# A change to a kernel

A Trainium2 kernel in raw Bass. Each change is traced through the code before it is run; then its result is given, and at the end why.

## The kernel

This version passes the check below. Parts that the changes do not touch are left out, as marked.

~~~python
from contextlib import ExitStack
import concourse.bass as bass
from concourse import mybir
F32 = mybir.dt.float32
I32 = mybir.dt.int32
BF16 = mybir.dt.bfloat16
ALU = mybir.AluOpType
ACT = mybir.ActivationFunctionType
AX = mybir.AxisListType
P = 128
NEG = -9.0e15
EPS = 1e-5
# ... lines 13 to 19 left out
SORTED = 48
TIES = 24
OPEN = 256
def scope(nc, ctx):
    def sb(name, shape, dt=F32):
        return ctx.enter_context(nc.sbuf_tensor(name, shape, dt))
    def ps(name, shape, dt=F32):
        return ctx.enter_context(nc.psum_tensor(name, shape, dt))
    def sem(name):
        return ctx.enter_context(nc.semaphore(name))
# ... lines 30 to 50 left out
def while_over(eng, flag, least, times, body):
# ... lines 52 to 54 left out
    with eng.If(eng.snap(flag) > least):
        with eng.Fori(0, side):
            with eng.If(eng.snap(flag) > least):
                with eng.Fori(0, side):
                    with eng.If(eng.snap(flag) > least):
                        with eng.Fori(0, side):
                            with eng.If(eng.snap(flag) > least):
                                body()
# ... lines 63 to 69 stand in the diff
        self.width = width
        self.scalars = sb("scalars", [P, len(self.NAMES), 2])
# ... lines 72 to 92 left out
    def one(self, name, k):
        return self.scalars[:, self.NAMES.index(name), k:k + 1]
# ... lines 95 to 101 left out
    def sort_tops(self, eng, n_seg):
        def tops(k):
            return self.cand[k][:, 0:n_seg, :].rearrange("p a b -> p (a b)")
# ... lines 105 to 117 left out
        eng.tensor_copy(self.both("whole"), self.both("total"))
    def solve_sorted(self, eng):
        both, one = self.both, self.one
        last, tau = self.sorted[:, :, SORTED - 1], self.sorted[:, :, SORTED]
        tops = [self.sorted[:, k, 0:SORTED] for k in range(2)]
# ... lines 123 to 148 left out
        both, one = self.both, self.one
# ... lines 150 to 157 left out
        step = FIRST_STEP
# ... lines 159 to 213 left out
        both = self.both
# ... lines 215 to 244 left out
        eng.tensor_scalar(both("scale"), both(strict), 2.0 ** -24, 1.0 - 2.0 ** -24, ALU.mult, ALU.add)
# ... lines 246 to 252 left out
        def one(name):
            return self.one(name, k)
# ... lines 255 to 274 left out
        step = FIRST_STEP
# ... lines 276 to 319 left out
        eng.tensor_scalar(one("scale"), one("strict"), 2.0 ** -24, 1.0 - 2.0 ** -24, ALU.mult, ALU.add)
# ... lines 321 to 349 left out
        eng.match_replace(out=self.work[:, :], in_to_replace=self.hits[:, 8 * n:8 * n + 8], in_values=src,
                          imm_value=BIG_E)
    def drop_ties(self, eng):
        eng.match_replace(out=self.work[:, ::-1], in_to_replace=self.drops[:, :], in_values=self.work[:, ::-1],
                          imm_value=-1.0)
# ... lines 355 to 358 left out
    def select(self, eng, k, e_pad, kind, flag, regs, both_ways):
        def another():
            self.another_round(eng, k, e_pad[:, 0:self.width])
            spread_flags(eng, [self.round])
            load_flag(eng, self.round, flag, regs)
        def more_ties():
# ... lines 365 to 372 left out
            load_flag(eng, self.round, flag, regs)
        def divide():
            if both_ways:
                self.find_drops(eng, k)
            self.find_ties(eng, k)
            self.mark_ties(eng, 0, e_pad)
# ... lines 379 to 385 stand in the diff
                self.mark_ties(eng, 0, e_pad)
            eng.drain()
            if both_ways:
                self.drop_ties(eng)
            with eng.If(eng.snap(flag) > 1):
# ... lines 391 to 412 left out
def layer0(nc, d, dims, H, ident):
    N, NP, T = dims
    PAIRS = T // 2
    CH = 512
    SEGS = [-(-NP // g) for g in SEG]
    NC = -(-NP // CH)
# ... lines 419 to 424 stand in the diff
        sb, ps, sem = scope(nc, ctx)
        qT = sb("qT", [DA, NP])
        kT = sb("kT", [P, NP])
        XT = sb("XT", [P, NP])
        XR = [sb(f"XR{i}", [P, T, P + 1]) for i in range(3)]
        adj = [sb(f"adj{i}", [P, NP]) for i in range(2)]
        e = [[sb(f"e{b}{k}", [P, NP + 8]) for k in range(2)] for b in range(2)]
# ... lines 432 to 439 stand in the diff
        W3T = sb("W3T", [P, DA])
# ... lines 441 to 450 stand in the diff
        accA = ps("accA", [P, P])
        xz = ps("xz", [P, 4, P])
        xt, zp = xz[:, 0:2, :], xz[:, 2:4, :]
# ... lines 454 to 456 left out
        adj_loaded = [sem(f"l0_adj_loaded{i}") for i in range(2)]
        adj_free = sem("l0_adj_free")
# ... lines 459 to 462 left out
        e_ready = sem("l0_e_ready")
        flags_ready, flagT_ready = sem("l0_flags_ready"), sem("l0_flagT_ready")
# ... lines 465 to 478 stand in the diff
        def seq(step, p, slot):
            return (p + step * PAIRS) * 2 + slot
        def over_pairs(eng, pair, tail=1):
            with eng.Fori(0, (PAIRS - tail) // 2) as pp:
                pair(pp * 2, 0, tail)
# ... lines 484 to 489 stand in the diff
            @block.sync
            def _(eng):
                eng.dma_start(XR[0][:, :, 0:P], d["x_rows"]).then_inc(loaded, 16)
                eng.dma_start(H[:, :, :], d["x_rows"]).then_inc(loaded, 16)
                eng.dma_start(XT[:, :], d["x_t"]).then_inc(loaded, 16)
                eng.dma_start(W1T[:, :], d["W1T"]).then_inc(loaded, 16)
                eng.dma_start(W2T[:, :], d["W2T"]).then_inc(loaded, 16)
# ... lines 497 to 511 stand in the diff
                eng.drain()
                eng.affine_select(out=ident[:, :], in_=ident[:, :], compare_op=ALU.not_equal, fill=1.0,
                                  base=0, pattern=[[-1, P]], channel_multiplier=1)
                eng.drain()
                eng.sem_inc(consts, 1)
                eng.wait_ge(loaded, 16 * N_LOADS)
                for step in range(2):
                    eng.wait_ge(lg_free, 2 + step * STEP_CH + PROJ)
                    def give_q(p, k):
                        eng.wait_ge(qs_free, seq(step, p, k) + 1)
# ... lines 522 to 564 stand in the diff
                eng.sem_inc(qs_free, 2)
                eng.sem_inc(wT_free, 2)
                eng.wait_ge(loaded, 16 * N_LOADS)
# ... lines 568 to 574 stand in the diff
                        eng.wait_ge(lg_free, n + 1)
                        eng.matmul(lg[n % 2][0:DA, 0:rhs.shape[1]], lhsT, rhs, start=True, stop=True)\
                           .then_inc(lg_ready, 1)
                    def logits(p, k):
                        eng.wait_ge(qs_ready, seq(step, p, k) + 1)
                        for c in range(NC):
                            n = chunk(step, p, k, c)
                            bank = chunk(step, 0, k, c) % 2
                            sl = cols(c, N)
                            eng.wait_ge(lg_free, n + 1)
                            eng.matmul(lg[bank][:, 0:sl.stop - sl.start], qs[k][:, :], kT[:, sl],
# ... lines 586 to 611 stand in the diff
                        def turn(c):
                            sl = cols(c)
                            for j in range(sl.start // P, sl.stop // P):
                                o = j * P - sl.start
                                mm = eng.transpose(tr[(k * NC + c) % 2][:, o:o + P],
                                                   e[b][k][:, j * P:(j + 1) * P], ident[:, :])
                            mm.then_inc(tr_ready, 1)
                        turn(0)
                        for c in range(NC):
# ... lines 621 to 623 left out
                            if c == 0:
                                eng.wait_ge(rowA_ready, t + 1)
                            sl = cols(c)
                            for j in range(sl.start // P, sl.stop // P):
                                o = j * P - sl.start
                                mm = eng.matmul(accA[:, :], wT[(k * NC + c) % 2][:, o:o + P], xa[:, j, 0:P],
                                                start=(j == 0), stop=(j == T - 1))
                            if c == NC - 1:
                                mm.then_inc(accA_ready, 1)
                                eng.drain()
                                eng.sem_inc(wT_free, 1)
# ... lines 635 to 667 stand in the diff
                        eng.wait_ge(lg_free, 2 + step * STEP_CH + c + 1)
                        project(1, W2T[:, :], h1[:, cols(c)], c)
                    for c in range(NC):
                        project(2, W3T[:, :], XT[:, cols(c)], c)
                    eng.wait_ge(lg_free, 2 + step * STEP_CH + PROJ)
                    for p in range(2):
                        logits(p, 0)
# ... lines 675 to 686 stand in the diff
                        eng.wait_ge(lg_ready, n + 1)
                        sl = cols(c)
                        eng.activation(dst[:, sl], lg[n % 2][0:DA, 0:sl.stop - sl.start], ACT.Copy)\
                           .then_inc(lg_free, 1)
                    def copy_logits(p, b, k):
                        for c in range(NC):
                            sl = cols(c, N)
                            eng.wait_ge(lg_ready, chunk(step, p, k, c) + 1)
                            eng.activation(e[b][k][:, sl], lg[chunk(step, 0, k, c) % 2][:, 0:sl.stop - sl.start],
                                           ACT.Copy).then_inc(lg_free, 1)
                    def exps(p, b, k):
                        eng.wait_ge(negmax_ready, seq(step, p, k) + 1)
                        eng.activation(e[b][k][:, 0:N], e[b][k][:, 0:N], ACT.Exp, bias=negmax[k],
                                       accum_out=total[k])
                    def exp_tops(p):
                        eng.wait_ge(tops_ready, turn_of(step, p) + 1)
                        for k in range(2):
                            tops = (find.sorted[:, k, :] if step == 0 else
                                    find.cand[k][:, 0:SEGS[1], :].rearrange("p a b -> p (a b)"))
# ... lines 706 to 717 stand in the diff
                            sl = cols(c)
                            n = t * NC + c
                            eng.wait_ge(tr_ready, n + 1)
                            eng.wait_ge(wT_free, n + 1)
                            eng.activation(wT[(k * NC + c) % 2][:, 0:sl.stop - sl.start],
# ... lines 723 to 759 stand in the diff
                            project(which, dst, c)
                    for k in range(2):
                        copy_logits(0, 0, k)
                    for k in range(2):
                        exps(0, 0, k)
# ... lines 765 to 771 stand in the diff
                kinds = [eng.alloc_register(f"tile_flag{k}") for k in range(2)]
# ... lines 773 to 776 left out
                find.set_constants(eng)
# ... lines 778 to 780 left out
                eng.sem_inc(zeroed, 1)
                for step in range(2):
                    def tops(p, b, k):
                        eng.wait_ge(lg_free, 2 + chunk(step, p, k, NC - 1) + 1)
                        eng.memset(gate[:, :], 0.0)
                        segment_tops(eng, e[b][k][:, 0:N], N, find.cand[k], SEG[step])
                        eng.drain()
                        eng.tensor_reduce(rowmax[k], find.cand[k][:, 0:SEGS[step], 0], AX.X, ALU.max)
                        eng.drain()
                        eng.tensor_scalar(negmax[k], rowmax[k], -1.0, None, ALU.mult).then_inc(negmax_ready, 1)
                    def give_tops():
# ... lines 792 to 794 left out
                        eng.sem_inc(tops_ready, 1)
                    def search(p):
                        eng.wait_ge(e_ready, turn_of(step, p) + 1)
                        eng.memset(gate[:, :], 0.0)
                        if step == 0:
                            find.solve_sorted(eng)
                        else:
                            find.solve_halving(eng, SEGS[1])
                        eng.sem_inc(flags_ready, 1)
                    def read_flags(p):
                        eng.wait_ge(flagT_ready, turn_of(step, p) + 1)
                        eng.tensor_reduce(find.flag_int[:, :], flagT[:, :, :], AX.X, ALU.max)
                        eng.drain()
                        for k in range(2):
                            eng.reg_load(kinds[k], find.flag_int[0:1, k:k + 1])
# ... lines 810 to 850 stand in the diff
    eng.tensor_reduce(stat[:, :], x[:, :, :], AX.X, ALU.add)
# ... lines 852 to 860 left out
    eng.tensor_scalar(stat[:, :], stat[:, :], 1.0 / P, EPS, ALU.mult, ALU.add).then_inc(var_ready, 1)
# ... lines 862 to 870 left out
def normalize(nc, d, dims, H):
    N, NP, T = dims
    with ExitStack() as ctx:
        sb, ps, sem = scope(nc, ctx)
# ... lines 875 to 903 left out
def graph_sums(nc, d, dims, H, ident, diag, epm, negs):
    N, NP, T = dims
    HEADS = 3
    BUFS = 4
    with ExitStack() as ctx:
        sb, ps, sem = scope(nc, ctx)
# ... lines 910 to 912 left out
        adj = [sb(f"g_adj{i}", [P, NP]) for i in range(BUFS)]
# ... lines 914 to 917 left out
        WT = sb("gat_WT_s", [P, HEADS, P])
        av = sb("gat_a_s", [P, HEADS, 2])
        V = sb("V", [P, 3, HEADS])
# ... lines 921 to 933 left out
        adj_loaded = [sem(f"g_adj_loaded{i}") for i in range(BUFS)]
        adj_free = sem("g_adj_free")
# ... lines 936 to 943 left out
        NC = -(-T // 4)
# ... lines 945 to 950 left out
        with nc.Block() as block:
            @block.sync
            def _(eng):
                eng.dma_start(WT[:, :, :], d["gat_WT"]).then_inc(loaded, 16)
                eng.dma_start(av[:, :, :], d["gat_a"]).then_inc(loaded, 16)
                def load(r, q):
                    t = r * BUFS + q
                    eng.wait_ge(adj_free, t + 1)
                    eng.dma_start(adj[q][:, :], d["adjT"][bass.ds(t * P, P), :]).then_inc(adj_loaded[q], 16)
# ... lines 960 to 964 left out
            def _(eng):
                eng.sem_inc(adj_free, BUFS)
                eng.sem_inc(mask_free, 2)
                for c in range(NC):
                    if c >= 2:
                        eng.wait_ge(hT_ready, c - 1)
                    for j in range(4 * c, min(4 * c + 4, T)):
                        mm = eng.transpose(tp[c % 2][:, (j % 4) * P:(j % 4 + 1) * P], H[:, j, :], ident[:, :])
                    mm.then_inc(hT_turned, 1)
                eng.wait_ge(loaded, 32)
                for h in range(HEADS):
                    mm = eng.matmul(vp[:, h, :], WT[:, h, :], av[:, h, :], start=True, stop=True)
                mm.then_inc(v_summed, 1)
                eng.wait_ge(hT_ready, NC)
                eng.wait_ge(v_ready, 1)
                for j in range(T):
                    mm = eng.matmul(yp[:, j, :], hT[:, j * P:(j + 1) * P], V[:, :, :].rearrange("p a b -> p (a b)"),
                                    start=True, stop=True)
                mm.then_inc(y_summed, 1)
                eng.wait_ge(y_ready, 1)
                eng.wait_ge(ones_ready, 1)
                def tile(r, q):
# ... lines 987 to 989 left out
                    for j in range(T):
                        mm = eng.matmul(sp[k], H[:, j, :], adj[q][:, j * P:(j + 1) * P],
                                        start=(j == 0), stop=(j == T - 1))
                    mm.then_inc(adj_free, 1)
# ... lines 994 to 1001 left out
                    eng.sem_inc(sums_ready, 1)
                    eng.sem_inc(mask_free, 1)
                over_tiles(eng, tile)
            @block.scalar
            def _(eng):
                eng.sem_inc(sums_copied, 2)
                for c in range(NC):
                    n = min(512, NP - c * 512)
                    eng.wait_ge(hT_turned, c + 1)
                    eng.activation(hT[:, c * 512:c * 512 + n], tp[c % 2][:, 0:n], ACT.Copy).then_inc(hT_ready, 1)
                def copy_sums(r, q):
# ... lines 1013 to 1018 left out
                    eng.sem_inc(sums_copied, 1)
                over_tiles(eng, copy_sums)
            @block.vector
            def _(eng):
                eng.memset(ones[:, :], 1.0).then_inc(ones_ready, 1)
                eng.wait_ge(v_summed, 1)
                for part in range(3):
                    mm = eng.tensor_copy(V[:, part, :], vp[:, :, part % 2])
                mm.then_inc(v_ready, 1)
# ... lines 1028 to 1061 left out
def attention(nc, d, dims, H, ident, epm, negs):
    N, NP, T = dims
    HEADS = 3
    PAIRS = T // 2
    NC = -(-NP // 512)
    PER_PAIR = 2 * HEADS * NC
    BANKS = 6
    RING = 6
    LEAD = BANKS - 1
    order = [(k, h) for k in range(2) for h in range(HEADS)]
    with ExitStack() as ctx:
        sb, ps, sem = scope(nc, ctx)
        EB = sb("EB", [P, 2 * HEADS, NP])
        adj = [sb(f"a_adj{i}", [P, NP]) for i in range(2)]
        adjT = sb("a_adjT", [P, NP])
# ... lines 1077 to 1079 left out
        W = sb("gat_W_s", [P, HEADS, P])
# ... lines 1081 to 1083 left out
        negmax = [sb(f"a_negmax{i}", [P, 1]) for i in range(HEADS)]
        den = [sb(f"a_den{i}", [P, 1]) for i in range(HEADS)]
        inv = [sb(f"a_inv{i}", [P, 1]) for i in range(HEADS)]
        rows = sb("a_rows", [P, P])
# ... lines 1088 to 1096 left out
        adj_loaded = [sem(f"a_adj_loaded{i}") for i in range(2)]
# ... lines 1098 to 1102 left out
        inv_ready = sem("a_inv_ready")
# ... lines 1104 to 1118 left out
        def seq(p, n):
            return p * 2 * HEADS + n
        def chunk(p, g):
            return p * PER_PAIR + g
        def over_pairs(eng, pair):
            pair(0, True, False)
            with eng.Fori(1, PAIRS - 1) as p:
                pair(p, False, False)
            pair(PAIRS - 1, False, True)
# ... lines 1128 to 1194 left out
                def turn_rows(p, n):
                    q = seq(p, n)
                    eng.wait_ge(rows_ready, q + 1)
                    if order[n][1] == 0:
                        eng.wait_ge(sup_copied, p * 2 + order[n][0])
                    eng.wait_ge(rowsT_ready, q)
                    eng.transpose(rt, rows[:, :], ident[:, :]).then_inc(rt_ready, 1)
# ... lines 1202 to 1211 left out
                def pair(p, first, last):
                    for g in range(PER_PAIR):
                        n, c = g // NC, g % NC
                        if g + LEAD < PER_PAIR or not last:
                            turn(p, g + LEAD, first and g + LEAD < PER_PAIR, c == 0 and not (first and g == 0))
                        before = None if first and n == 0 else (p, n - 1) if n else (p - 1, len(order) - 1)
                        if before is not None and c == 3:
                            turn_rows(*before)
                        if before is not None and c == NC - 1:
                            project(*before)
                        eng.wait_ge(pT_ready, chunk(p, g) + 1)
                        if c == 0 and before is not None:
                            eng.wait_ge(rows_ready, seq(p, n))
                        for j in blocks(c):
                            mm = eng.matmul(acc[:, :], pT[g % RING][:, (j % 4) * P:(j % 4 + 1) * P],
                                            H[:, j, :], start=(j == 0), stop=(j == T - 1))
                        mm.then_inc(acc_ready if c == NC - 1 else pT_free, 1)
# ... lines 1229 to 1249 left out
                def copy_rows(p, n):
                    eng.wait_ge(acc_ready, seq(p, n) + 1)
                    eng.wait_ge(inv_ready, seq(p, n) + 1)
                    eng.activation(rows[:, :], acc[:, :], ACT.Copy, scale=inv[order[n][1]][:, :])\
                       .then_inc(rows_ready, 1)
# ... lines 1255 to 1267 left out
                def pair(p, first, last):
                    for n in range(len(order)):
                        before = None if first and n == 0 else (p, n - 1) if n else (p - 1, len(order) - 1)
                        if before is not None:
                            copy_rows(*before)
                        if n + 2 < len(order) or not last:
                            exp(p, n + 2)
                        if before is not None:
                            copy_turned(*before)
# ... lines 1277 to 1347 left out
                def pair(p, first, last):
                    for n in range(len(order)):
                        if n + 2 < len(order) or not last:
                            logits(p, n + 2, first and n == 0)
                        inverse(p, n)
                        weigh(p, n, first)
# ... lines 1354 to 1356 left out
def gates_and_output(nc, d, dims, H, ident, diag):
    N, NP, T = dims
    PAIRS = T // 2
    G = 4
    with ExitStack() as ctx:
        sb, ps, sem = scope(nc, ctx)
# ... lines 1363 to 1397 left out
        with nc.Block() as block:
# ... lines 1399 to 1430 left out
            def _(eng):
                eng.wait_ge(loaded, 16 * 12)
                eng.wait_ge(ones_ready, 1)
                def sums(p, b):
# ... lines 1435 to 1438 left out
                    RZ, NN = slice(0, 2 * P), slice(2 * P, 3 * P)
# ... lines 1440 to 1508 left out
def program(nc, d, dims):
    N, NP, T = dims
    with ExitStack() as ctx:
        sb, ps, sem = scope(nc, ctx)
        H = sb("H", [P, T, P])
        ident = sb("ident", [P, P])
# ... lines 1515 to 1522 left out
def kernel(x, adj, L0_gnn_W1, L0_gnn_W2, L0_gnn_W3, L0_gnn_U1, L0_gnn_U2, L0_gnn_ln_g, L0_gnn_ln_b,
# ... lines 1524 to 1529 left out
    N, D = x.shape
    T = -(-N // P)
    T += T % 2
    NP = T * P
    rows = np.concatenate([x] + [x[-1:]] * (NP - N), axis=0)
# ... lines 1535 to 1561 left out
~~~

## The check

Each version is built for the chip and then run in the instruction-level simulator with its race detector on. The run must end, and the outputs must be finite and agree with the reference within bounds. A version can fail by a data race, a semaphore race, a deadlock, NaN or inf, wrong values, a read of memory that it has not written, or a refusal by the build. The simulator fills memory that was never written with NaN and refuses most reads of bytes that still belong to an earlier tile.

## Change 1, to the kernel above

~~~diff
--- before.py
+++ after.py
@@ -63,7 +63,7 @@
 class Search:
     NAMES = ("total", "whole", "theta", "value", "tau", "lo", "cut", "cut_eff", "cut_kept", "above", "best", "left",
              "over", "up", "known", "reaches", "covers", "partial", "short", "strict", "backward", "cut_dropped", "scale", "levels", "shut", "mass_hi", "rowmax",
-             "negmax", "inv_sum", "inv_kept0", "inv_kept1", "kept",
+             "negmax", "inv_kept0", "inv_kept1", "kept",
              "r_above0", "r_theta", "r_below", "r_was", "r_stays", "r_moves", "r_tau", "r_hi", "r_value", "r_bound",
              "r_above", "r_known", "r_up", "r_mass")
     def __init__(self, sb, width):
@@ -379,7 +379,9 @@
             eng.reg_mov(flag, kind)
             with eng.If(eng.snap(kind) > OPEN - 1):
                 eng.drain()
-                another()
+                with eng.Fori(0, 2):
+                    with eng.If(eng.snap(flag) > OPEN - 1):
+                        another()
                 while_over(eng, flag, OPEN - 1, self.width // 8, another)
                 eng.drain()
                 self.find_ties(eng, k)
@@ -419,6 +421,8 @@
     DA = d["W2T"].shape[0]
     PROJ = 3 * NC
     STEP_CH = PROJ + T * NC
+    UNITS = 2 * PAIRS
+    TURN = PAIRS // 2
     def cols(c, end=NP):
         return slice(c * CH, min((c + 1) * CH, end))
     with ExitStack() as ctx:
@@ -432,8 +436,8 @@
         wT = [sb(f"wT{i}", [P, CH]) for i in range(2)]
         find = Search(sb, NP)
         h1 = find.work[0:DA, 0:NP]
-        rowmax, negmax, inv_sum, total, kept = (
-            [find.one(n, k) for k in range(2)] for n in ("rowmax", "negmax", "inv_sum", "total", "kept"))
+        rowmax, negmax, total, kept = (
+            [find.one(n, k) for k in range(2)] for n in ("rowmax", "negmax", "total", "kept"))
         inv_kept = [[find.one(f"inv_kept{b}", k) for k in range(2)] for b in range(2)]
         W1T = sb("W1T", [P, DA])
         W2T = sb("W2T", [DA, DA])
@@ -441,10 +445,11 @@
         UT = sb("UT", [P, 2, 2, P])
         qs = [sb(f"qs{i}", [P, P]) for i in range(2)]
         gate = sb("gate", [P, 1])
-        rawR = [sb(f"rawR{i}", [P, P + 1]) for i in range(2)]
-        rowR = [sb(f"rowR{i}", [P, P]) for i in range(2)]
-        rowA = [sb(f"rowA{i}", [P, P]) for i in range(2)]
-        xTR, xTA, zs = sb("xTR", [P, 2, P]), sb("xTA", [P, 2, P]), sb("zs", [P, 2, P])
+        inv_sums = sb("inv_sums", [P, T])
+        rawR = [[sb(f"rawR{s}{k}", [P, P + 1]) for k in range(2)] for s in range(2)]
+        rowA = [sb(f"rowA{k}", [P, P]) for k in range(2)]
+        xT = sb("xT", [P, 2, P])
+        zsR, zsA = sb("zsR", [P, 2, P]), sb("zsA", [P, 2, P])
         lg = [ps(f"lg{i}", [P, CH]) for i in range(2)]
         tr = [ps(f"tr{i}", [P, CH]) for i in range(2)]
         accR = ps("accR", [P, P + 1])
@@ -465,14 +470,16 @@
         w_ready = sem("l0_w_ready")
         tr_ready = sem("l0_tr_ready")
         wT_ready, wT_free = sem("l0_wT_ready"), sem("l0_wT_free")
-        accR_ready, rawR_ready = sem("l0_accR_ready"), sem("l0_rawR_ready")
-        sum_ready, inv_ready = sem("l0_sum_ready"), sem("l0_inv_ready")
-        rowR_ready = sem("l0_rowR_ready")
-        xtR_ready, xTR_ready = sem("l0_xtR_ready"), sem("l0_xTR_ready")
         accA_ready, rowA_ready = sem("l0_accA_ready"), sem("l0_rowA_ready")
         xtA_ready, xTA_ready = sem("l0_xtA_ready"), sem("l0_xTA_ready")
-        z_ready, zs_ready = sem("l0_z_ready"), sem("l0_zs_ready")
-        added = sem("l0_added")
+        zA_ready, zsA_ready = sem("l0_zA_ready"), sem("l0_zsA_ready")
+        addedA = sem("l0_addedA")
+        accR_ready, accR_read = sem("l0_accR_ready"), sem("l0_accR_read")
+        inv_ready, rowR_ready = sem("l0_inv_ready"), sem("l0_rowR_ready")
+        hop_done = sem("l0_hop_done")
+        xtR_ready, xTR_ready = sem("l0_xtR_ready"), sem("l0_xTR_ready")
+        zR_ready, zsR_ready = sem("l0_zR_ready"), sem("l0_zsR_ready")
+        addedR = sem("l0_addedR")
         N_LOADS = 8
         def turn_of(step, p):
             return p + step * PAIRS
@@ -484,6 +491,24 @@
                 pair(pp * 2 + 1, 1, tail)
             for p in range((PAIRS - tail) // 2 * 2, PAIRS):
                 pair(p, p % 2, PAIRS - 1 - p)
+        def units_of(p, hop):
+            if hop == 0:
+                return [(p * 2 + 1, 1), (p * 2 + 2, 0)]
+            if hop == 1:
+                return [(p * 2, 0), (p * 2 + 1, 1)]
+            return [(PAIRS, 1)]
+        def over_pairs_with_rows(eng, pair):
+            with eng.Fori(0, TURN // 2) as pp:
+                pair(pp * 2, 0, 3, 0)
+                pair(pp * 2 + 1, 1, 3, 0)
+            pair(TURN, TURN % 2, 3, 2)
+            with eng.Fori(0, (PAIRS - TURN - 3) // 2) as pp:
+                pair(pp * 2 + TURN + 1, (TURN + 1) % 2, 3, 1)
+                pair(pp * 2 + TURN + 2, TURN % 2, 3, 1)
+            for p in range(TURN + 1 + (PAIRS - TURN - 3) // 2 * 2, PAIRS):
+                pair(p, p % 2, PAIRS - 1 - p, 1)
+        def hop_of(hop):
+            return 0 if hop == 0 else 1
         def chunk(step, p, slot, c):
             return step * STEP_CH + PROJ + (p * 2 + slot) * NC + c
         with nc.Block() as block:
@@ -497,15 +522,16 @@
                 eng.dma_start(W3T[:, :], d["W3T"]).then_inc(loaded, 16)
                 eng.dma_start(UT[:, 0, :, :], d["U1T"]).then_inc(loaded, 16)
                 eng.dma_start(UT[:, 1, :, :], d["U2T"]).then_inc(loaded, 16)
-                for step in range(2):
-                    with eng.Fori(0, PAIRS) as p:
+                for hop in range(2):
+                    with eng.Fori(0, PAIRS) as q:
                         for k in range(2):
-                            eng.wait_ge(adj_free, seq(step, p, k) + 1)
-                            eng.dma_start(adj[k][:, :], d["adjT"][bass.ds((p * 2 + k) * P, P), :]).then_inc(adj_loaded[k], 16)
-                eng.wait_ge(added, 2 * PAIRS + 1)
+                            eng.wait_ge(adj_free, seq(hop, q, k) + 1)
+                            eng.dma_start(adj[k][:, :], d["adjT"][bass.ds((q * 2 + k) * P, P), :]).then_inc(adj_loaded[k], 16)
+                eng.wait_ge(addedA, 2 * PAIRS)
+                eng.wait_ge(addedR, UNITS)
             @block.gpsimd
             def _(eng):
-                eng.sem_inc(added, 1)
+                eng.sem_inc(hop_done, 2)
                 eng.memset(ident[:, :], 0.0)
                 for k in range(3):
                     eng.memset(XR[k][:, :, P:P + 1], 1.0)
@@ -522,43 +548,57 @@
                         eng.tensor_copy(qs[k][0:DA, :], qT[:, bass.ds((p * 2 + k) * P, P)])
                         eng.drain()
                         eng.sem_inc(qs_ready, 1)
-                    def add_self(p, k):
-                        src = XR[0] if step == 0 else XR[2]
-                        eng.wait_ge(rawR_ready, seq(step, p, k) + 2)
-                        eng.tensor_tensor(rawR[k][:, :], rawR[k][:, :], src[:, bass.ds(p * 2 + k, 1), :]
-                                          .rearrange("p a n -> p (a n)"), ALU.add)
-                        eng.drain()
-                        eng.sem_inc(sum_ready, 1)
-                    def give_rows(p, k):
-                        eng.wait_ge(inv_ready, seq(step, p, k) + 1)
-                        eng.tensor_tensor(rowR[k][:, :], rawR[k][:, 0:P], inv_sum[k].to_broadcast([P, P]), ALU.mult)
-                        eng.drain()
-                        eng.sem_inc(rowR_ready, 1)
-                        if step == 0:
-                            eng.tensor_copy(XR[2][:, bass.ds(p * 2 + k, 1), 0:P], rowR[k][:, :].unsqueeze(1))
                     def give_attended(p):
                         if step == 0:
                             eng.wait_ge(xTA_ready, turn_of(step, p) + 1)
                             for k in range(2):
                                 eng.tensor_copy(XR[1][:, bass.ds(p * 2 + k, 1), 0:P], rowA[k][:, :].unsqueeze(1))
-                            eng.tensor_copy(XT[:, bass.ds(p * 2 * P, 2 * P)], xTA[:, :, :].rearrange("p a n -> p (a n)"))
-                        eng.wait_ge(zs_ready, turn_of(step, p) + 2)
-                        eng.tensor_tensor(H[:, bass.ds(p * 2, 2), :], H[:, bass.ds(p * 2, 2), :], zs[:, :, :], ALU.add)
-                        eng.drain()
-                        eng.sem_inc(added, 1)
+                            eng.tensor_copy(XT[:, bass.ds(p * 2 * P, 2 * P)], xT[:, :, :].rearrange("p a n -> p (a n)"))
+                        eng.wait_ge(zsA_ready, turn_of(step, p) + 2)
+                        eng.tensor_tensor(H[:, bass.ds(p * 2, 2), :], H[:, bass.ds(p * 2, 2), :], zsA[:, :, :], ALU.add)
+                        eng.drain()
+                        eng.sem_inc(addedA, 1)
+                    def scale_rows(u, s):
+                        eng.wait_ge(inv_ready, u + 1)
+                        for k in range(2):
+                            eng.tensor_tensor(rawR[s][k][:, 0:P], rawR[s][k][:, 0:P],
+                                              inv_sums[:, bass.ds(u * 2 + k, 1)].to_broadcast([P, P]), ALU.mult)
+                        eng.drain()
+                        eng.sem_inc(rowR_ready, 2)
+                        for k in range(2):
+                            eng.tensor_copy(XR[2][:, bass.ds(u * 2 + k, 1), 0:P], rawR[s][k][:, 0:P].unsqueeze(1))
+                        eng.drain()
+                        eng.sem_inc(hop_done, 1)
+                    def add_rows(u, hop):
+                        q = u - hop * PAIRS
+                        eng.wait_ge(zsR_ready, u + 1)
+                        eng.tensor_tensor(H[:, bass.ds(q * 2, 2), :], H[:, bass.ds(q * 2, 2), :], zsR[:, :, :], ALU.add)
+                        eng.drain()
+                        eng.sem_inc(addedR, 1)
                     def pair(p, b, rest):
-                        add_self(p, 0)
-                        add_self(p, 1)
                         if rest >= 2:
                             give_q(p + 2, 0)
                             give_q(p + 2, 1)
-                        give_rows(p, 0)
-                        give_rows(p, 1)
+                        give_attended(p)
+                    def pair_with_rows(p, b, rest, hop):
+                        if rest >= 2:
+                            give_q(p + 2, 0)
+                            give_q(p + 2, 1)
+                        if hop == 0:
+                            for u, s in units_of(p, hop):
+                                scale_rows(u, s)
+                        for u, s in units_of(p, hop):
+                            add_rows(u, hop_of(hop))
                         give_attended(p)
                     for p in range(2):
                         give_q(p, 0)
                         give_q(p, 1)
-                    over_pairs(eng, pair, tail=3)
+                    if step == 0:
+                        over_pairs(eng, pair, tail=3)
+                    else:
+                        scale_rows(0, 0)
+                        add_rows(0, 0)
+                        over_pairs_with_rows(eng, pair_with_rows)
             @block.tensor
             def _(eng):
                 eng.sem_inc(adj_free, 2)
@@ -568,7 +608,6 @@
                 eng.wait_ge(consts, 1)
                 eng.wait_ge(zeroed, 1)
                 for step in range(2):
-                    xf = XR[0] if step == 0 else XR[2]
                     xa = XR[0] if step == 0 else XR[1]
                     def project(which, lhsT, rhs, c):
                         n = step * STEP_CH + which * NC + c
@@ -586,26 +625,35 @@
                                        start=True, stop=True).then_inc(lg_ready, 1)
                         eng.drain()
                         eng.sem_inc(qs_free, 1)
-                    def rows(p, k):
-                        eng.wait_ge(adj_loaded[k], (p + step * PAIRS + 1) * 16)
-                        eng.wait_ge(rawR_ready, seq(step, p, k) + 1)
-                        for j in range(T):
-                            mm = eng.matmul(accR[:, :], adj[k][:, j * P:(j + 1) * P], xf[:, j, :],
-                                            start=(j == 0), stop=(j == T - 1))
-                        mm.then_inc(accR_ready, 1)
-                        eng.drain()
-                        eng.sem_inc(adj_free, 1)
+                    def rows(u, hop):
+                        xf = XR[0] if hop == 0 else XR[2]
+                        for k in range(2):
+                            eng.wait_ge(adj_loaded[k], (u + 1) * 16)
+                            eng.wait_ge(accR_read, u * 2 + k + 1)
+                            eng.matmul(accR[:, :], ident[:, :],
+                                       xf[:, bass.ds((u - hop * PAIRS) * 2 + k, 1), :].rearrange("p a n -> p (a n)"),
+                                       start=True, stop=False)
+                            for j in range(T):
+                                mm = eng.matmul(accR[:, :], adj[k][:, j * P:(j + 1) * P], xf[:, j, :],
+                                                start=False, stop=(j == T - 1))
+                            mm.then_inc(accR_ready, 1)
+                            eng.drain()
+                            eng.sem_inc(adj_free, 1)
+                    def turn_rows(u, s):
+                        eng.wait_ge(rowR_ready, u * 2 + 2)
+                        for k in range(2):
+                            mm = eng.transpose(xt[:, k, :], rawR[s][k][:, 0:P], ident[:, :])
+                        mm.then_inc(xtR_ready, 1)
+                    def update_rows(u, hop):
+                        eng.wait_ge(xTR_ready, u + 1)
+                        for k in range(2):
+                            mm = eng.matmul(zp[:, k, :], xT[:, k, :], UT[:, 0, hop, :], start=True, stop=True)
+                        mm.then_inc(zR_ready, 1)
                     def turn_flags(p):
                         eng.wait_ge(flags_ready, turn_of(step, p) + 1)
                         for k in range(2):
                             mm = eng.transpose(flagT[:, k, :], find.flags[:, k:k + 1], ident[:, :])
                         mm.then_inc(flagT_ready, 1)
-                    def turn_rows(p):
-                        eng.wait_ge(rowR_ready, seq(step, p, 1) + 1)
-                        eng.wait_ge(zs_ready, turn_of(step, p) + 1)
-                        for k in range(2):
-                            mm = eng.transpose(xt[:, k, :], rowR[k][:, :], ident[:, :])
-                        mm.then_inc(xtR_ready, 1)
                     def attend(p, b, k):
                         t = seq(step, p, k)
                         eng.wait_ge(w_ready, t + 1)
@@ -635,33 +683,49 @@
                             else:
                                 mm.then_inc(wT_free, 1)
                     def turn_attended(p):
-                        eng.wait_ge(xTR_ready, turn_of(step, p) + 1)
                         eng.wait_ge(rowA_ready, seq(step, p, 1) + 2)
+                        eng.wait_ge(zsA_ready, turn_of(step, p) + 1)
                         for k in range(2):
                             mm = eng.transpose(xt[:, k, :], rowA[k][:, :], ident[:, :])
                         mm.then_inc(xtA_ready, 1)
                     def update(p):
                         eng.wait_ge(xTA_ready, turn_of(step, p) + 1)
                         for k in range(2):
-                            eng.matmul(zp[:, k, :], xTR[:, k, :], UT[:, 0, step, :], start=True, stop=False)
-                            mm = eng.matmul(zp[:, k, :], xTA[:, k, :], UT[:, 1, step, :], start=False, stop=True)
-                        mm.then_inc(z_ready, 1)
+                            mm = eng.matmul(zp[:, k, :], xT[:, k, :], UT[:, 1, step, :], start=True, stop=True)
+                        mm.then_inc(zA_ready, 1)
                     def pair(p, b, rest):
-                        rows(p, 0)
-                        rows(p, 1)
-                        if step == 1:
-                            turn_flags(p)
                         attend(p, b, 0)
-                        if step == 0 and rest:
+                        if rest:
                             turn_flags(p + 1)
-                        turn_rows(p)
                         attend(p, b, 1)
                         if rest >= 2:
                             logits(p + 2, 0)
                             logits(p + 2, 1)
                         turn_attended(p)
                         update(p)
-                    eng.wait_ge(added, step * PAIRS + 1)
+                    def pair_with_rows(p, b, rest, hop):
+                        units = units_of(p, hop)
+                        if hop == 2:
+                            eng.wait_ge(hop_done, PAIRS + 2)
+                        for u, s in units:
+                            rows(u, hop_of(hop))
+                        turn_flags(p)
+                        attend(p, b, 0)
+                        eng.wait_ge(zsA_ready, turn_of(step, p) + 1)
+                        turn_rows(*units[0])
+                        attend(p, b, 1)
+                        if rest >= 2:
+                            logits(p + 2, 0)
+                            logits(p + 2, 1)
+                        update_rows(units[0][0], hop_of(hop))
+                        for u, s in units[1:]:
+                            eng.wait_ge(zsR_ready, u)
+                            turn_rows(u, s)
+                            update_rows(u, hop_of(hop))
+                        eng.wait_ge(zsR_ready, units[-1][0] + 1)
+                        turn_attended(p)
+                        update(p)
+                    eng.wait_ge(addedA, step * PAIRS)
                     for c in range(NC):
                         project(0, W1T[:, :], XT[:, cols(c)], c)
                     for c in range(NC):
@@ -675,12 +739,20 @@
                         logits(p, 1)
                     if step == 0:
                         turn_flags(0)
-                    over_pairs(eng, pair, tail=3)
+                        over_pairs(eng, pair, tail=3)
+                    else:
+                        rows(0, 0)
+                        eng.wait_ge(zsA_ready, PAIRS + 1)
+                        turn_rows(0, 0)
+                        update_rows(0, 0)
+                        eng.wait_ge(zsR_ready, 1)
+                        over_pairs_with_rows(eng, pair_with_rows)
             @block.scalar
             def _(eng):
                 eng.sem_inc(lg_free, 2)
-                for copied in (rawR_ready, zs_ready, rowA_ready):
-                    eng.sem_inc(copied, 1)
+                eng.sem_inc(rowA_ready, 1)
+                eng.sem_inc(accR_read, 1)
+                eng.sem_inc(zsA_ready, 1)
                 for step in range(2):
                     def project(which, dst, c):
                         n = step * STEP_CH + which * NC + c
@@ -706,12 +778,27 @@
                             eng.activation(tops, tops, ACT.Exp, bias=negmax[k])
                         eng.drain()
                         eng.sem_inc(e_ready, 1)
-                    def copy_rows(p, k):
-                        eng.wait_ge(accR_ready, seq(step, p, k) + 1)
-                        eng.activation(rawR[k][:, :], accR[:, :], ACT.Copy).then_inc(rawR_ready, 1)
-                    def copy_turned_rows(p):
-                        eng.wait_ge(xtR_ready, turn_of(step, p) + 1)
-                        eng.activation(xTR[:, :, :], xt, ACT.Copy).then_inc(xTR_ready, 1)
+                    def copy_rows(u, s, hop):
+                        if hop == 0:
+                            eng.wait_ge(hop_done, u + 1)
+                        for k in range(2):
+                            eng.wait_ge(accR_ready, u * 2 + k + 1)
+                            if hop == 0:
+                                eng.activation(rawR[s][k][:, :], accR[:, :], ACT.Copy).then_inc(accR_read, 1)
+                            else:
+                                eng.activation(rawR[s][k][:, 0:P], accR[:, 0:P], ACT.Copy,
+                                               scale=inv_sums[:, bass.ds((u - PAIRS) * 2 + k, 1)])\
+                                   .then_inc(accR_read, 1)
+                        if hop:
+                            eng.drain()
+                            eng.sem_inc(rowR_ready, 2)
+                    def copy_turned_rows(u):
+                        eng.wait_ge(xtR_ready, u + 1)
+                        eng.activation(xT[:, :, :], xt, ACT.Copy).then_inc(xTR_ready, 1)
+                    def copy_update_rows(u):
+                        eng.wait_ge(zR_ready, u + 1)
+                        eng.wait_ge(addedR, u)
+                        eng.activation(zsR[:, :, :], zp, ACT.Copy).then_inc(zsR_ready, 1)
                     def copy_attended(p, b, k):
                         t = seq(step, p, k)
                         for c in range(NC):
@@ -723,37 +810,48 @@
                                            tr[(k * NC + c) % 2][:, 0:sl.stop - sl.start],
                                            ACT.Copy).then_inc(wT_ready, 1)
                         if k == 0:
-                            eng.wait_ge(added, turn_of(step, p) + 1)
+                            eng.wait_ge(addedA, turn_of(step, p))
                         eng.wait_ge(accA_ready, t + 1)
                         eng.activation(rowA[k][:, :], accA[:, :], ACT.Copy, scale=inv_kept[b][k])\
                            .then_inc(rowA_ready, 1)
+                    def copy_turned_attended(p):
+                        eng.wait_ge(xtA_ready, turn_of(step, p) + 1)
+                        eng.activation(xT[:, :, :], xt, ACT.Copy).then_inc(xTA_ready, 1)
                     def copy_update(p):
-                        eng.wait_ge(xtA_ready, turn_of(step, p) + 1)
-                        eng.activation(xTA[:, :, :], xt, ACT.Copy).then_inc(xTA_ready, 1)
-                        eng.wait_ge(z_ready, turn_of(step, p) + 1)
-                        eng.activation(zs[:, :, :], zp, ACT.Copy).then_inc(zs_ready, 1)
+                        eng.wait_ge(zA_ready, turn_of(step, p) + 1)
+                        eng.activation(zsA[:, :, :], zp, ACT.Copy).then_inc(zsA_ready, 1)
                     def pair(p, b, rest):
-                        if step == 0:
-                            if rest:
-                                exps(p + 1, 1 - b, 0)
-                            copy_rows(p, 0)
-                            if rest:
-                                exps(p + 1, 1 - b, 1)
-                                exp_tops(p + 1)
-                            copy_rows(p, 1)
-                        else:
-                            copy_rows(p, 0)
-                            copy_rows(p, 1)
-                            if rest:
-                                exps(p + 1, 1 - b, 0)
-                                exps(p + 1, 1 - b, 1)
-                                exp_tops(p + 1)
+                        if rest:
+                            exps(p + 1, 1 - b, 0)
                         copy_attended(p, b, 0)
-                        copy_turned_rows(p)
+                        if rest:
+                            exps(p + 1, 1 - b, 1)
+                            exp_tops(p + 1)
                         copy_attended(p, b, 1)
                         if rest >= 2:
                             copy_logits(p + 2, b, 0)
                             copy_logits(p + 2, b, 1)
+                        copy_turned_attended(p)
+                        copy_update(p)
+                    def pair_with_rows(p, b, rest, hop):
+                        units = units_of(p, hop)
+                        for u, s in units:
+                            copy_rows(u, s, hop_of(hop))
+                        if rest:
+                            exps(p + 1, 1 - b, 0)
+                            exps(p + 1, 1 - b, 1)
+                            exp_tops(p + 1)
+                        copy_attended(p, b, 0)
+                        copy_turned_rows(units[0][0])
+                        copy_attended(p, b, 1)
+                        if rest >= 2:
+                            copy_logits(p + 2, b, 0)
+                            copy_logits(p + 2, b, 1)
+                        copy_update_rows(units[0][0])
+                        for u, s in units[1:]:
+                            copy_turned_rows(u)
+                            copy_update_rows(u)
+                        copy_turned_attended(p)
                         copy_update(p)
                     for which, dst in enumerate((h1, qT, kT[0:DA, :])):
                         for c in range(NC):
@@ -765,7 +863,13 @@
                     exp_tops(0)
                     for k in range(2):
                         copy_logits(1, 1, k)
-                    over_pairs(eng, pair, tail=3)
+                    if step == 0:
+                        over_pairs(eng, pair, tail=3)
+                    else:
+                        copy_rows(0, 0, 0)
+                        copy_turned_rows(0)
+                        copy_update_rows(0)
+                        over_pairs_with_rows(eng, pair_with_rows)
             @block.vector
             def _(eng):
                 flag = eng.alloc_register("round_flag")
@@ -810,41 +914,41 @@
                     def select(p, b, k):
                         find.select(eng, k, e[b][k][:, :], kinds[k], flag, regs, step == 1)
                         eng.reciprocal(inv_kept[b][k], kept[k]).then_inc(w_ready, 1)
-                    def invert_sums(p):
+                    def invert_sums(u, s):
                         for k in range(2):
-                            eng.wait_ge(sum_ready, seq(step, p, k) + 1)
-                            eng.reciprocal(inv_sum[k], rawR[k][:, P:P + 1]).then_inc(inv_ready, 1)
-                    if step == 0:
-                        def whole(p, b, before):
-                            tops(p, b, 0)
-                            tops(p, b, 1)
+                            eng.wait_ge(accR_read, u * 2 + k + 2)
+                            inv = eng.reciprocal(inv_sums[:, bass.ds(u * 2 + k, 1)], rawR[s][k][:, P:P + 1])
+                        inv.then_inc(inv_ready, 1)
+                    def pair(p, b, rest):
+                        search(p)
+                        if rest:
+                            tops(p + 1, 1 - b, 0)
+                        read_flags(p)
+                        select(p, b, 0)
+                        select(p, b, 1)
+                        if rest:
+                            tops(p + 1, 1 - b, 1)
                             give_tops()
-                            if before is not None:
-                                invert_sums(before)
-                            search(p)
-                            read_flags(p)
-                            select(p, b, 0)
-                            select(p, b, 1)
-                        whole(0, 0, None)
-                        with eng.Fori(0, (PAIRS - 1) // 2) as pp:
-                            whole(pp * 2 + 1, 1, pp * 2)
-                            whole(pp * 2 + 2, 0, pp * 2 + 1)
-                        invert_sums(PAIRS - 1)
-                        continue
-                    def pair(p, b, rest):
+                    def pair_with_rows(p, b, rest, hop):
                         search(p)
                         if rest:
                             tops(p + 1, 1 - b, 0)
                             tops(p + 1, 1 - b, 1)
                             give_tops()
                         read_flags(p)
+                        if hop == 0:
+                            for u, s in units_of(p, hop):
+                                invert_sums(u, s)
                         select(p, b, 0)
-                        invert_sums(p)
                         select(p, b, 1)
                     tops(0, 0, 0)
                     tops(0, 0, 1)
                     give_tops()
-                    over_pairs(eng, pair)
+                    if step == 0:
+                        over_pairs(eng, pair)
+                    else:
+                        invert_sums(0, 0)
+                        over_pairs_with_rows(eng, pair_with_rows)
 def layernorm_rows(eng, x, sq, stat, rstd, std_ready, var_ready, turn, T):
     def spread(v):
         return v[:, :].unsqueeze(2).to_broadcast([P, T, P])
~~~

### Trace

1. The diff in order.
- `NAMES` drops "inv_sum".
- `divide` gains a two-trip guarded loop before `while_over`.
- `UNITS` and `TURN` are added.
- Buffers: `inv_sums`, a 2x2 `rawR`, one `xT`, and `zsR`/`zsA` replace `rowR`, `xTR`, `xTA` and `zs`.
- Semaphores split into A and R sets, with `accR_read` and `hop_done` new.
- `units_of` and `over_pairs_with_rows` are added.
- Sync loads `adj` by hop.
- GpSimd, tensor, scalar and vector move both row hops into step 1. The self term becomes an `ident` matmul into `accR`.
- Step 0 on vector is reordered.

2. Do the units cover everything? Hop 0 pairs give 2p+1 and 2p+2, after a prologue unit 0. Pair `TURN` gives unit `PAIRS`, and later pairs give 2p and 2p+1. With PAIRS = 9 and TURN = 4:
- prologue 0; pairs 0..3 give 1..8; pair 4 gives 9; pairs 5..8 give 10..17. That is 18 = `UNITS`.
- The slot is u % 2 throughout.

The old code's `whole` loop over `(PAIRS - 1) // 2` already required odd PAIRS. `Fori(0, TURN // 2)` covers 0..TURN-1 only for even TURN; with PAIRS = 11 pair 4 would be missed. N is not printed. The parity terms `(k * NC + c) % 2` and `c == 3` fit NC = 5, T = 18, PAIRS = 9, but that is not proof. This remains an open condition on the shape.

3. Tail trips, PAIRS = 9. The second `Fori` has (9-4-3)//2 = 1 trip, giving pairs 5 (b=1) and 6 (b=0). Python then runs 7 and 8 with rest 1 and 0. Pair 6 calls `logits(8)`, which is legal; 7 and 8 call none. Slot b is p % 2 everywhere.

4. `adj`. Loads wait `adj_free` ≥ 2u+k+1. The count after unit u-1, side k, is 2+2(u-1)+k+1 = 2u+k+1. `rows` waits `adj_loaded[k]` ≥ 16(u+1), one load per unit. The counts agree, and each increment follows a drain on PE.

5. `accR`. `rows` waits `accR_read` ≥ 2u+k+1 with an initial 1, so the preceding copy has completed. The `ident` matmul has `start=True`, the rest `start=False`; they write the same 129 columns, so the bits are set before accumulation, as the Trainium skill's PSUM page requires. `consts` is waited on before `ident` is used. Column 128 of `XR` is memset to 1, so the sum includes the self term: the same value as the old `add_self`.

6. Can `rawR[s]` be overwritten early? For hop 0, `copy_rows(u)` waits `hop_done` ≥ u+1, initially 2, so units through u-2 have been scaled and copied into `XR[2]`. PE's transposes of u-2 are covered because ACT passed `copy_turned_rows(u-2)`, which waits `xtR_ready`. At unit PAIRS there is no `hop_done` wait on ACT, but `accR_ready` for it comes from PE after `eng.wait_ge(hop_done, PAIRS + 2)`. That same wait completes `XR[2]` before hop 1 reads it.

7. Scaling. Vector waits `accR_read` ≥ 2u+k+2, where the initial 1 makes this exactly copy k done. One `inv_ready` follows the second reciprocal on a strict FIFO queue, and GpSimd waits u+1. Hop 1 on ACT uses `inv_sums` of u-PAIRS, all written in hop 0 and reached through `hop_done`. `rowR_ready` is raised by GpSimd in hop 0 and ACT in hop 1; those phases are ordered by `hop_done`, so no threshold can be met by the wrong increment.

8. The `xz` bank and shared `xT`. In each pair p after pair 0, PE waits `zsA_ready` ≥ turn+1, so the last ACT read of the bank is over, before `turn_rows`; in pair 0 the prologue's `eng.wait_ge(zsR_ready, 1)` does this. Then come the `xT` copy, `update_rows`, the `zsR` copy; the second unit waits `zsR_ready` ≥ u, and `turn_attended` waits for the last unit. Each PE write thus follows the ACT read of that bank. Each `xT` overwrite follows a `zR_ready` or `zA_ready` wait, so the matmuls reading it are finished. In step 0 GpSimd also reads `xT`; ACT's `wait_ge(addedA, turn)` covers pair p-1, and step 1's projections start after `addedA` ≥ PAIRS.

9. `zsR`, `zsA` and H. `copy_update_rows(u)` waits `addedR` ≥ u, and GpSimd's `add_rows(u)` waits `zsR_ready` ≥ u+1. `zsA` starts at 1 and is waited on at turn+2. Both H additions are on GpSimd with drains between, and sync waits for `2 * PAIRS` and `UNITS`, which are the final counts.

10. Is there a cycle in step 1?
- Prologue: ACT `copy_rows(0,0,0)` needs PE `rows`; vector inverts; GpSimd scales after `give_q`; PE turns. All proceed.
- Pair 0: ACT copies units 1 and 2 with `hop_done` at 3 after unit 0, meeting 2 and 3. PE then runs `turn_flags`; vector does `read_flags`, inverts, selects; GpSimd scales; PE reaches `turn_rows` after `attend(0)`. ACT's order (attended 0, turned rows, attended 1, logits, update) matches PE's.
- Pair 4: `hop_done` reaches 11 = PAIRS+2 after unit 8.
- Pair 8: units 16 and 17 finish, without further logits.

No cycle appears.

11. Step 0's reorder. `tops(p+1, k=0)` precedes `select(p)`, and `tops(p+1, k=1)` follows it. ACT's `exps(p+1, 0)` writes `total[0]` after `negmax_ready`, hence after `search(p)`. `give_tops` comes after both selects, so `sorted` is not replaced early. Step 1 already ran both tops before select; whether step 0's select reads `cand` is in left-out lines. PE's `turn_flags(p+1)` waits for the search, which needs `exp_tops(p+1)`, placed by ACT before `copy_attended(p, 1)`; PE needs only `attend(p, 0)` for that. No cycle.

12. `divide`: the two guarded trips repeat the condition `while_over` tests, and `flag` equals `kind` at entry. The work is unchanged.

13. Operands. `xf[:, bass.ds(...)]` moves along the free dimension, legal as a 128-partition moving operand. The `scale` column is a [128,1] operand at a register offset; the Trainium skill does not say whether its builder form accepts that. Buffer growth is under 200 bytes per partition.

14. Weighing. No printed ordering is broken. The riskiest new access is hop 1's read of `XR[2]`, closed by `eng.wait_ge(hop_done, PAIRS + 2)`. The remaining doubts are the parity of `TURN`, which would stop the run if odd, and the dynamic `scale` operand. The forecast is a pass.

Verdict before the run: it passes the check (chance of passing: 73 in 100).

### Result

The version passed the check. It also gave the right result on a Trainium2 chip.

## Why change 1 passed

A near version failed with a data race:

~~~text
PsumBankConflict: PSUM bank conflict (core 0): Activation READ(xz) and the earlier PE WRITE(xz) both use PSUM bank 6, partitions 0-31, and nothing orders them: the earlier instruction is PE instruction #1974 and engine Activation is only synchronized with PE instructions through #1972.
Prior Instruction I-2556 :  PE Matmult out=[dt.float32@xz_set+128:[[512, 128], [1, 128]]] in=[dt.float32@ident_set:[[128, 128], [1, 128]], dt.float32@rawR01_set:[[129, 128], [1, 128]]] start_tensor_calc=True stop_tensor_calc=True is_transpose=True tile_size=(128, 128) tile_position=(0, 0)  update:S[l0_xtR_ready]++1
[cut]
~~~

From that version to this one (the hunks that bear on the fault; 2 others are left out):

~~~diff
--- before.py
+++ after.py
@@ -685,4 +685,5 @@
                     def turn_attended(p):
                         eng.wait_ge(rowA_ready, seq(step, p, 1) + 2)
+                        eng.wait_ge(zsA_ready, turn_of(step, p) + 1)
                         for k in range(2):
                             mm = eng.transpose(xt[:, k, :], rowA[k][:, :], ident[:, :])
@@ -712,4 +712,5 @@
                         turn_flags(p)
                         attend(p, b, 0)
+                        eng.wait_ge(zsA_ready, turn_of(step, p) + 1)
                         turn_rows(*units[0])
                         attend(p, b, 1)
@@ -719,9 +720,9 @@
                         update_rows(units[0][0], hop_of(hop))
                         for u, s in units[1:]:
+                            eng.wait_ge(zsR_ready, u)
                             turn_rows(u, s)
-                            eng.wait_ge(zsR_ready, u)
                             update_rows(u, hop_of(hop))
+                        eng.wait_ge(zsR_ready, units[-1][0] + 1)
                         turn_attended(p)
-                        eng.wait_ge(zsR_ready, units[-1][0] + 1)
                         update(p)
                     eng.wait_ge(addedA, step * PAIRS)
@@ -742,4 +743,5 @@
                     else:
                         rows(0, 0)
+                        eng.wait_ge(zsA_ready, PAIRS + 1)
                         turn_rows(0, 0)
                         update_rows(0, 0)
@@ -751,4 +753,5 @@
                 eng.sem_inc(rowA_ready, 1)
                 eng.sem_inc(accR_read, 1)
+                eng.sem_inc(zsA_ready, 1)
                 for step in range(2):
                     def project(which, dst, c):
~~~

The easiest place to break is PSUM tile `xz`. `xt, zp = xz[:, 0:2, :], xz[:, 2:4, :]` splits 4 x 128 fp32, or 2048 bytes, which the PSUM page gives as one bank. A transpose into `xt` therefore conflicts with an Activation read of `zp`, although the columns differ; that page states this rule, and the message names the conflict by bank and partitions.

In the near version both `zsR_ready` waits shown stood only before the matmuls that write `zp`, after the transposes had already been issued, and the `zsA_ready` waits that this version adds before the transposes were absent. Its message names I-2556: a transpose of `rawR01` into `xz_set+128` that raises `l0_xtR_ready`. That is `turn_rows` with s = 0, k = 1. The Activation READ was synchronized only through PE #1972, before this write #1974, so it is likely a `zp` copy. The message does not say which unit it was.

This version puts the waits before the transposes. `eng.wait_ge(zsA_ready, PAIRS + 1)` guards unit 0, `eng.wait_ge(zsA_ready, turn_of(step, p) + 1)` guards the first unit of each pair after pair 0, and `eng.wait_ge(zsR_ready, u)` guards the second. `turn_attended` waits likewise. `eng.sem_inc(zsA_ready, 1)` supplies the initial count, so turn+1 means that every earlier `copy_update` has completed. The near version on a chip: not run.

The trace in hindsight. The forecast was right. Step 8 decided it: it treats `xz` as one shared bank and closes each PE write with the `zsA_ready` and `zsR_ready` waits, which are the lines the near version lacked or placed too late. It does not quote the prologue's `PAIRS + 1` wait, and step 14 ranked the `XR[2]` read as riskier.



The result settles two open doubts: the run ended, so the parity of `TURN` suits the tested shape, and the register-offset `scale` column built and gave right values. Step 2's PAIRS = 9 is an inference, since N is not printed. Step 11's question about what step 0's selection reads rested on left-out lines.

To carry over. When a change adds or moves PE writes into a PSUM tile whose halves share one bank, check that the wait on the last copy out of either half stands before the first PE write to the bank, transposes included, rather than only before the matmul into the half that was copied.
